# A change to a kernel

A Trainium2 kernel in raw Bass. Each change is traced through the code before it is run; then its result is given, and at the end why.

## The inputs

The reference program's inputs, by name, type and shape:

~~~text
x: float32 [32, 256, 256]
ctx_1024: float32 [32, 77, 256]
L0_xattn_Wk: float32 [256, 256]
L0_xattn_Wv: float32 [256, 256]
L0_xattn_bv: float32 [256]
L0_xattn_Wq: float32 [256, 256]
L0_xattn_bq: float32 [256]
L0_xattn_Wo: float32 [256, 256]
L0_xattn_bo: float32 [256]
L0_ffn_norm_w: float32 [256]
L0_ffn_Wg: float32 [8, 256]
L0_ffn_Wq: float32 [256, 256]
L0_ffn_Wk: float32 [8, 256, 256]
L0_ffn_Wv: float32 [8, 256, 256]
L0_ffn_Wf: float32 [8, 256, 256]
L0_ffn_gnorm_w: float32 [256]
L0_ffn_Wo: float32 [256, 256]
~~~

## The kernel

This version passes the check below. Parts that the changes do not touch are left out, as marked.

~~~python
from contextlib import ExitStack
import concourse.bass as bass
from concourse import mybir
ALU = mybir.AluOpType
ACT = mybir.ActivationFunctionType
F32 = mybir.dt.float32
I32 = mybir.dt.int32
AX = mybir.AxisListType.X
P = 128
B, T, D = 32, 256, 256
K = 77
E, HEADS, HD = 8, 4, 64
TPB = T // P
KT = D // P
NT = B * T // P
EPS = 1e-5
ISQ = D ** -0.5
GN = 1.0 / 8.0
REG = B * T + P
NCH = 2 * B * T // P + E - 1
EVEN = NCH - NCH % 2
PADROW = E * REG
NG = B // 2
TG = 2 * TPB
WPC = KT * E * 3 * D // NG
RW = 2 * D + 4
CB_, CN_, CE_, CU_ = 2 * D, 2 * D + 1, 2 * D + 2, 2 * D + 3
NOUT = 3 * B * T + P
def wait(eng, sem, count):
    if isinstance(count, int) and count <= 0:
        return
    eng.wait_ge(sem, count)
def turns(eng, first, lo, hi, last, body, per=2):
    for b in range(first, lo):
        body(b, b % per)
    with eng.Fori(lo // per, hi // per) as i:
        for u in range(per):
            body(i * per + u, u)
    for b in range(hi, last):
        body(b, b % per)
def hold(eng, sem):
    eng.sem_inc(sem, 1)
def within(b, lo, hi):
    return not isinstance(b, int) or lo <= b < hi
def upto(count):
    return min(count, NCH) if isinstance(count, int) else count
def ahead(count):
    return min(count, 2 * NG) if isinstance(count, int) else count
def xattn_gsa_moe(nc, x, ctxT, wk, wq, wv, woT, bqc, bvc, bo, nwc, wqgT, wfkvT, gwc, fwoT, out):
    with ExitStack() as ctx:
        def sb(name, shape, dt=F32):
            return ctx.enter_context(nc.sbuf_tensor(name, shape, dt))
        S = {}
        def sem(*names):
            for n in names:
                S[n] = ctx.enter_context(nc.semaphore(n))
        rows_d = nc.dram_tensor("rows_d", [PADROW + E * P, RW], F32).ap()
        exp_d = nc.dram_tensor("exp_d", [NOUT, D], F32).ap()
        ps = ctx.enter_context(nc.psum_tensor("ps", [P, 8, 512], F32))
        X1 = sb("X1", [P, NT, D])
        W = sb("W", [P, KT, E * 3 * D])
        GW = sb("GW", [P, KT, D])
# ... lines 63 to 65 left out
        cumT = sb("cumT", [P, P])
        halves = sb("halves", [P, 2])
        ones = sb("ones", [P, P])
        mhalf = sb("mhalf", [P, TG])
        BNT = sb("BNT", [P, NT, 2])
        D21 = sb("D21", [P, NT])
        RW1 = sb("RW1", [P, NT])
        RW2 = sb("RW2", [P, NT])
        RWT = sb("RWT", [P, NT])
        vtmp = sb("vtmp", [P, 3, KT])
        gcol = sb("gcol", [P, KT])
        PADR = sb("PADR", [P, RW])
        MACC = sb("MACC", [P, 2, 2, E])
        eoff = sb("eoff", [P, E])
        cio = sb("cio", [P, NCH])
        CNTI = sb("CNTI", [P, E], I32)
        NCI = sb("NCI", [P, E], I32)
        NCF = sb("NCF", [P, E])
        CEND = sb("CEND", [P, E])
        COEF = sb("COEF", [P, E])
        GE = sb("GE", [P, E, NCH])
        ECOL = sb("ECOL", [P, NCH])
        ECOLB = sb("ECOLB", [P, NCH])
        RTAB = sb("RTAB", [P, NCH])
        ETI = sb("ETI", [P, NCH], I32)
        RTI = sb("RTI", [P, NCH], I32)
        PDF = sb("PDF", [P, E])
        PDI = sb("PDI", [P, E], I32)
        keep, phase = ctx, ExitStack()
        ctx = phase
        wtmp = sb("wtmp", [P, 4, KT, D])
# ... lines 97 to 101 left out
        WQG = sb("WQG", [P, KT, D + E])
        MS1 = sb("MS1", [P, KT])
        MSN = sb("MSN", [P, KT])
        XS = sb("XS", [P, 2, TG, D])
        wrev = sb("wrev", [P, TG, E])
        CTX = sb("CTX", [P, 2, KT, 2, K])
        KQ = sb("KQ", [P, 2, 3, 2, K])
        VO = sb("VO", [P, 2, 2, D])
# ... lines 110 to 113 left out
        XNT = sb("XNT", [P, 2, TPB, KT, P])
        SS = sb("SS", [P, TG, K])
        MX = sb("MX", [P, TG])
        SM = sb("SM", [P, TG, K])
        PR = sb("PR", [P, TG, K + 1])
        RI = sb("RI", [P, TG])
        PT = sb("PT", [K + 1, TG, P])
# ... lines 121 to 126 left out
        ROW = sb("ROW", [P, 2, TG, RW])
        YT = sb("YT", [P, 2, TPB, KT, P])
        AQ = sb("AQ", [P, 2, TPB, D])
        EQ = sb("EQ", [P, 2, TPB, D])
        LQ = sb("LQ", [P, 2, TPB, D])
# ... lines 132 to 134 left out
        KEY = sb("KEY", [P, 2, TG])
        SEL = sb("SEL", [P, 2, TG, E])
        L2 = sb("L2", [P, TG, E])
        LG = sb("LG", [P, TG, E])
        MASK = sb("MASK", [P, 2, 3, E])
        POSK = sb("POSK", [P, 2, TG, E])
        IDF = sb("IDF", [P, 2, TG])
        IDX = sb("IDX", [P, 2, 2 * TG], I32)
        phase.close()
        ctx = keep
        X = sb("X", [P, 2, RW])
        META = sb("META", [P, 2, 4])
        IDO = sb("IDO", [P, 2, 1], I32)
        XT = sb("XT", [P, 2, 4, P])
        AB = sb("AB", [P, 2 * D])
        LN_ = sb("LN_", [P, 2 * D])
        LS = sb("LS", [P, 2, 2 * D])
        SG = sb("SG", [P, D])
        EG = sb("EG", [P, D])
        KV = sb("KV", [P, 2, 2, HEADS, HD])
        DEC = sb("DEC", [P, 2, D])
        EN = sb("EN", [P, D])
        EF = sb("EF", [P, 2, 2, 2])
        SIN = sb("SIN", [P, 2, D])
        SLA = sb("SLA", [P, 2, D])
        KST = sb("KST", [P, 2, 4, P])
        MSK = sb("MSK", [P, 2, P])
        RM = sb("RM", [P, 2, P])
        SEGL = sb("SEGL", [P, 2, 1])
        CONT = sb("CONT", [P, 2, 1])
        FAC = sb("FAC", [P, 2, 2])
        AM = sb("AM", [P, 2, HEADS, P])
        QTM = sb("QTM", [P, 2, 2, P])
        SP_ = sb("SP_", [P, 2, 2, 2, 2, HD])
        ST = sb("ST", [P, 2, 2, 2, HD])
        HK = sb("HK", [P, 2, 2, P])
        OKD = sb("OKD", [P, D])
        MXO = sb("MXO", [P, HEADS])
        SBO = sb("SBO", [P, D])
        EO = sb("EO", [P, D])
        SMO = sb("SMO", [P, HEADS])
        RIN = sb("RIN", [P, 2, HEADS])
        QVG = sb("QVG", [P, D])
        QVGT = sb("QVGT", [P, 2, 2, P])
        QVM = sb("QVM", [P, 2, 2, P])
        TM = sb("TM", [P, 2, HEADS, P])
        OV = sb("OV", [P, 2, D])
        OC = W[:, 0, 0:16 * D].rearrange("p (u k t d) -> p u k t d", u=4, k=2, t=TPB)
        OM = W[:, 0, 16 * D:18 * D].rearrange("p (t d) -> p t d", t=TPB)
        SQS = W[:, 0, 18 * D:20 * D].rearrange("p (t d) -> p t d", t=TPB)
        OS = W[:, 1, 0:4 * D].rearrange("p (u t d) -> p u t d", u=2, t=TPB)
        OT = W[:, 1, 4 * D:8 * D].rearrange("p (u t k n) -> p u t k n", u=2, t=TPB, k=KT)
        FO = W[:, 1, 8 * D:16 * D].rearrange("p (u t d) -> p u t d", u=4, t=TPB)
        SQ = sb("SQ", [P, 2, TPB])
# ... lines 189 to 194 left out
        sem("m1c", "vo_cb", "kq_ps", "kq", "vo_ps", "vo", "bn1", "stat1", "ve1", "rstd1", "xnT_ps", "xnT", "s_ps", "soft",
            "p", "sump", "ri", "pT_ps", "pT", "attn_ps", "x1", "bn2", "stat2", "ve2", "comb", "y", "yT_ps", "yT", "qg_ps",
            "lg", "siga", "sigb", "lsq", "rowq", "route", "d21", "cbcn", "ce", "macc", "rank_ps", "idx", "base", "turn")
        sem("tab", "tables", "zero", "states0")
        sem("xT_ps", "xT", "fk_ps", "seg_ps", "v_ps", "ab", "ex", "ln", "ls", "sg", "eg", "kk", "vv", "g_ps",
            "dec", "en", "ef", "sin", "seg", "last", "sla", "kT_ps", "kT", "msk", "rm", "segl",
            "cont", "fac", "a_ps", "am", "qtm", "h_ps", "sp", "st", "hk_ps", "hk", "ok_ps", "okd", "mxo", "sbo",
            "eo", "smo", "rin", "qvg", "qvgT_ps", "qvgT", "qvm", "t_ps", "tm", "ov_ps", "ov", "ido")
        sem("seg2", "seg3", "rwd", "rwe", "rw", "om", "os", "sq", "ve3", "rs3", "osT_ps", "osT", "fo_ps", "fo")
        block = ctx.enter_context(nc.Block())
        def phase_a_over(eng):
            for name, per in (("rank_ps", 1), ("attn_ps", 2), ("qg_ps", 2), ("s_ps", 2), ("pT_ps", 1), ("xnT", 2), ("yT", 2),
                              ("pT", 1), ("siga", 4), ("sigb", 4), ("idx", 1), ("rowq", 2), ("ri", 1), ("cbcn", 1),
                              ("ce", 1), ("d21", 1)):
                eng.wait_ge(S[name], per * NG)
            eng.wait_ge(S["base"], 1)
            eng.wait_ge(S["macc"], 2 * NG)
            eng.wait_ge(S["comb"], 2 * NG)
            for u in range(2):
                eng.wait_ge(S[f"d_scat{u}"], 64 * NG)
        @block.sync
        def _(sp):
            for i, w_ in enumerate((wk, wq, wv, woT)):
                sp.dma_start(wtmp[:, i], w_.rearrange("(k p) n -> p k n", p=P)).then_inc(S["d_w0"], 16)
            sp.dma_start(vtmp[:, 0], bqc).then_inc(S["d_w0"], 16)
            sp.dma_start(vtmp[:, 1], bvc).then_inc(S["d_w0"], 16)
# ... lines 221 to 223 left out
            before, before2 = sp.alloc_register("before"), sp.alloc_register("before2")
            def load(m, u):
                if isinstance(m, int):
                    nb, nx = m - 1, 2 * m - 2
                else:
                    sp.reg_add(before, m, -1)
                    sp.reg_mul(before2, before, 2)
                    nb, nx = before, before2
                wait(sp, S["xnT_ps"], nx)
                sp.dma_start(XS[:, u].rearrange("p (b t) d -> p b (t d)", b=2),
                             x[bass.ds(m * 2 * T, 2 * T), :].rearrange("(b p t) d -> p b (t d)", b=2, t=TPB))\
                    .then_inc(S[f"d_xs{u}"], 16)
                for x2 in range(2):
                    sp.dma_start(X1[:, bass.ds(m * TG + x2 * TPB, TPB), :],
                                 x[bass.ds(m * 2 * T + x2 * T, T), :].rearrange("(p t) d -> p t d", t=TPB))\
                        .then_inc(S[f"d_x{u}"], 16)
                wait(sp, S["kq_ps"], nb)
                wait(sp, S["vo_ps"], nb)
                sp.dma_start(CTX[:, u], ctxT[bass.ds(m * P, P), :].rearrange("p (k b n) -> p k b n", k=KT, b=2))\
                    .then_inc(S[f"d_c{u}"], 16)
            load(0, 0)
            load(1, 1)
            sp.dma_start(gcol[:, :], gwc).then_inc(S["d_w2"], 16)
            sp.dma_start(GW[:, :, :], fwoT.rearrange("(k p) n -> p k n", p=P)).then_inc(S["d_w2"], 16)
            turns(sp, 2, 4, NG, NG, load)
            sp.wait_ge(S["zero"], 3)
            for i in range(E):
                sp.dma_start(rows_d[PADROW + i * P:PADROW + (i + 1) * P, :], PADR[:, :]).then_inc(S["d_pad"], 16)
            sp.wait_ge(S["tables"], 1)
            for e in range(E):
                r = sp.value_load(PDI[0:1, e:e + 1], min_val=0, max_val=PADROW)
                sp.dma_start(rows_d[bass.ds(r, P), :], PADR[:, :]).then_inc(S["d_padw"], 16)
            sp.wait_ge(S["d_pad"], 16 * E)
            sp.wait_ge(S["d_padw"], 16 * E)
            phase_a_over(sp)
            used, added = sp.alloc_register("used"), sp.alloc_register("added")
            def row(c, u):
                if isinstance(c, int):
                    nu, na = c - 1, 2 * c - 2
                else:
                    sp.reg_add(used, c, -1)
                    sp.reg_mul(added, used, 2)
                    nu, na = used, added
                r = sp.value_load(RTI[0:1, bass.ds(c, 1)], min_val=0, max_val=PADROW + (E - 1) * P)
                wait(sp, S["xT_ps"], nu)
                wait(sp, S["seg"], nu)
                wait(sp, S["seg2"], nu)
                wait(sp, S["seg3"], na)
                sp.dma_start(X[:, u, :], rows_d[bass.ds(r, P), :]).then_inc(S[f"d_row{u}"], 16)
            turns(sp, 0, 4, EVEN, NCH, row)
            sp.wait_ge(S["d_o0"], 16 * ((NCH + 1) // 2))
            sp.wait_ge(S["d_o1"], 16 * (NCH // 2))
            def pair(b, u):
                if isinstance(b, int):
                    nu = b - 3
                else:
                    sp.reg_add(used, b, -3)
                    nu = used
                wait(sp, S["os"], nu)
                for k in range(2):
                    sp.dma_start(OC[:, u, k], exp_d[bass.ds(b * T + k * B * T, T), :]
                                 .rearrange("(p t) d -> p t d", t=TPB)).then_inc(S[f"d_oc{u}"], 16)
            turns(sp, 0, 4, B, B, pair, 4)
        @block.gpsimd
        def _(g):
            i_ = lambda t, pat, base, cm: nc.gpsimd.iota(t, pat, base=base, channel_multiplier=cm,
                                                         allow_small_or_imprecise_dtypes=True).then_inc(S["iota"], 1)
            g.memset(ident[:, :], 0.0).then_inc(S["cmem"], 1)
            g.memset(triM[:, :], 1.0).then_inc(S["cmem"], 1)
            g.memset(triS[:, :], 1.0).then_inc(S["cmem"], 1)
            g.memset(cumT[:, :], GN).then_inc(S["cmem"], 1)
            g.memset(ones[:, :], 1.0).then_inc(S["cmem"], 1)
            g.memset(mhalf[:, :], -0.5).then_inc(S["cmem"], 1)
            g.wait_ge(S["cmem"], 6)
            sel = lambda t, op, cm, st, fill: g.affine_select(
                out=t, in_=t, compare_op=op, fill=fill, base=0, pattern=[[st, P]], channel_multiplier=cm)\
                .then_inc(S["csel"], 1)
            sel(ident[:, :], ALU.not_equal, 1, -1, 1.0)
            i_(wrev[:, :, :], [[0, TG], [-1, E]], E, 0)
            i_(eoff[:, :], [[REG, E]], 0, 0)
            i_(BNT[:, :, 1], [[T, B], [1, TPB]], B * T, TPB)
            i_(BNT[:, :, 0], [[1, B], [0, TPB]], 0, 0)
            i_(MACC[:, 0, 0, :], [[REG // P, E]], 0, 0)
            i_(cio[:, :], [[1, NCH]], 0, 0)
            sel(triM[:, :], ALU.is_ge, -1, 1, 0.0)
            sel(triS[:, :], ALU.is_gt, -1, 1, 0.0)
            sel(cumT[:, :], ALU.is_ge, -1, 1, 0.0)
            g.memset(PADR[:, :], 0.0).then_inc(S["zero"], 1)
            g.wait_ge(S["zero"], 1)
            g.memset(PADR[:, CB_:CB_ + 1], -0.5).then_inc(S["zero"], 1)
            i_(PADR[:, CN_:CN_ + 1], [[0, 1]], 3 * B * T, 1)
            g.memset(ROW[:, :, :, CU_:CU_ + 1], 0.0).then_inc(S["cmem"], 1)
            g.wait_ge(S["iota"], 7)
            g.wait_ge(S["zero"], 2)
            g.wait_ge(S["cmem"], 7)
            g.memset(PADR[:, CU_:CU_ + 1], 0.0).then_inc(S["zero"], 1)
            def pair(i, u):
                def at(k):
                    return i - k, (u + k) % 2, within(i, k, NG + k)
                m, w, on = at(0)
                if on:
                    wait(g, S["soft"], 3 * m - 5)
                    wait(g, S["stat1"], m + 1)
                    hold(g, S["turn"])
                    g.tensor_scalar(VE1[:, :], MV1[:, w, :, 1], 1.0, EPS, ALU.mult, ALU.add).then_inc(S["ve1"], 1)
                    wait(g, S["ve1"], m + 1)
                    g.tensor_tensor(RS1[:, w, :], VE1[:, :], mhalf[:, :], ALU.pow).then_inc(S["rstd1"], 1)
                m, w, on = at(3)
                if on:
                    wait(g, S["macc"], 2 * m)
                    wait(g, S["rank_ps"], m - 1)
                    wait(g, S["route"], 15 * m + 13)
                    g.tensor_tensor(MACC[:, w, 1, :], MACC[:, w, 0, :], MASK[:, 0, 1, :], ALU.add).then_inc(S["macc"], 1)
                m, w, on = at(2)
                if on:
                    wait(g, S[f"d_scat{w}"], 64 * (m - w))
                    hold(g, S["turn"])
                    g.tensor_copy(ROW[:, w, :, CB_:CN_ + 1], BNT[:, bass.ds(m * TG, TG), :]).then_inc(S["cbcn"], 1)
                m, w, on = at(3)
                if on:
# ... lines 344 to 348 left out
                if on:
                    wait(g, S["route"], 15 * m + 4)
                    hold(g, S["turn"])
                    g.tensor_scalar(ROW[:, w, :, CE_], KEY[:, 0, :], -1.0, float(E), ALU.mult, ALU.add)\
                        .then_inc(S["ce"], 1)
                    wait(g, S["route"], 15 * m + 7)
                    g.tensor_tensor(D21[:, bass.ds(m * TG, TG)], M2v[:, :], M1v[:, :], ALU.subtract)\
                        .then_inc(S["d21"], 1)
                    wait(g, S["cbcn"], m + 1)
                    wait(g, S["ce"], m + 1)
                    wait(g, S["idx"], m + 1)
                    for x2 in range(2):
                        wait(g, S["y"], 2 * m + 1 + x2)
                        wait(g, S["rowq"], 2 * m + 1 + x2)
                        hold(g, S["turn"])
# ... lines 364 to 374 left out
                if on:
# ... lines 376 to 382 left out
                    wait(g, S["ve2"], 2 * m + 2)
                    g.tensor_tensor(CO2[:, w, :], VE2[:, :], mhalf[:, :], ALU.pow).then_inc(S["comb"], 1)
                    wait(g, S["comb"], 2 * m + 1)
                    g.tensor_tensor(MB2[:, w, :], NM2[:, :], CO2[:, w, :], ALU.mult).then_inc(S["comb"], 1)
            turns(g, 0, 6, NG, NG + 3, pair)
            def chunk(c, u):
                def at(k):
                    return c - k, (u + k) % 2, within(c, k, NCH + k)
# ... lines 391 to 405 left out
                if on:
# ... lines 407 to 417 left out
                    g.tensor_tensor(META[:, w, 1:2], ECOL[:, bass.ds(m, 1)], X[:, w, CE_:CE_ + 1], ALU.subtract)\
                        .then_inc(S["seg2"], 1)
                    wait(g, S["seg2"], m + 1)
                    hold(g, S["turn"])
                    g.tensor_scalar(META[:, w, 2:3], META[:, w, 1:2], 0.0, -float(B * T), ALU.is_equal, ALU.mult)\
                        .then_inc(S["seg3"], 1)
                    wait(g, S["seg3"], 2 * m + 1)
                    g.tensor_tensor(META[:, w, 1:2], META[:, w, 2:3], X[:, w, CN_:CN_ + 1], ALU.add)\
                        .then_inc(S["seg3"], 1)
                m, w, on = at(3)
                if on:
                    wait(g, S["ov"], m + 1)
                    wait(g, S["ido"], m + 1)
                    wait(g, S[f"d_o{1 - w}"], 8 * (m + 1 - (1 - w)))
                    hold(g, S["turn"])
                    g.indirect_dma_start(exp_d, bass.IndirectOffsetOnAxis(ap=IDO[:, w, :], axis=0),
                                         OV[:, w, :], None).then_inc(S[f"d_o{w}"], 16)
                m, w, on = at(0)
                if on:
                    wait(g, S["segl"], m + 2)
# ... lines 438 to 447 left out
                    wait(g, S["ok_ps"], m - 1)
                    g.tensor_tensor(QTM[:, w], XT[:, w, 2:4, :],
                                    RM[:, w].unsqueeze(1).broadcast_to([P, 2, P]), ALU.mult).then_inc(S["qtm"], 1)
                m, w, on = at(2)
                if on:
                    wait(g, S["seg3"], 2 * m + 2)
                    wait(g, S[f"d_o{w}"], 8 * (m - w))
                    hold(g, S["turn"])
                    g.tensor_copy(IDO[:, w, :], META[:, w, 1:2])\
                        .then_inc(S["ido"], 1)
            phase_a_over(g)
            g.wait_ge(S["tables"], 1)
            g.wait_ge(S["segl"], 1)
            g.wait_ge(S["ef"], 1)
            g.wait_ge(S["states0"], 3)
            turns(g, 0, 6, EVEN, NCH + 3, chunk)
            def final(b, u):
                w = u % 2
                wait(g, S["fo"], 2 * b - 2)
                wait(g, S["sq"], 2 * b + 2)
                hold(g, S["turn"])
                g.tensor_scalar(VE3[:, w], SQ[:, w], 1.0 / D, EPS, ALU.mult, ALU.add).then_inc(S["ve3"], 1)
                wait(g, S["ve3"], b + 1)
                g.tensor_tensor(RS3[:, w, :], VE3[:, w], mhalf[:, 0:TPB], ALU.pow).then_inc(S["rs3"], 1)
            turns(g, 0, 4, B, B, final, 4)
        @block.tensor
        def _(pe):
# ... lines 475 to 487 left out
            for eb in range(KT):
                last = mm(ps[:, 3, 0:D], vtmp[:, 1, eb:eb + 1].broadcast_to([P, P]), wtmp[:, 3, eb, :],
                          start=(eb == 0), stop=(eb == KT - 1))
            last.then_inc(S["m_ps"], 1)
            pe.wait_ge(S["m1"], 2)
            pe.wait_ge(S["m2"], 1)
# ... lines 494 to 496 left out
                def at(k):
                    return i - k, (u + k) % 2, within(i, k, NG + k)
# ... lines 499 to 619 left out
            def expert(m, w):
                pe.reg_mov(nexte[w], pe.value_load(ETI[0:1, bass.ds(m, 1)], min_val=0, max_val=E - 1))
            def expert_of(w):
                return pe.snap(nexte[w], min_val=0, max_val=E - 1)
            def chunk(c, u):
                def at(k):
                    return c - k, (u + k) % 2, within(c, k, NCH + k)
# ... lines 627 to 746 left out
            def final(b, u):
                w = u % 2
                if within(b, 0, B):
                    wait(pe, S["osT"], b - 1)
                    wait(pe, S["os"], b + 1)
                    for t in range(TPB):
                        for k in range(KT):
                            last = tr(ps[:, w, (t * KT + k) * P:(t * KT + k + 1) * P], OS[:, w, t, k * P:(k + 1) * P])
                    last.then_inc(S["osT_ps"], 1)
                if within(b, 1, B + 1):
                    m, v = b - 1, 1 - w
                    wait(pe, S["fo"], 2 * m - 2)
                    wait(pe, S["osT"], m + 1)
                    for t in range(TPB):
                        for k in range(KT):
                            last = mm(ps[:, 2 + v, t * D:(t + 1) * D], OT[:, v, t, k, :], GW[:, k, :],
                                      start=(k == 0), stop=(k == KT - 1))
                    last.then_inc(S["fo_ps"], 1)
            turns(pe, 0, 4, B, B + 1, final, 4)
        @block.scalar
        def _(act):
            A = nc.scalar.activation
            act.preload_act_table_set("natural_log_exp_and_others")
            act.wait_ge(S["m_ps"], 1)
            A(wb[:, :], ps[:, 2, 0:KT], ACT.Copy).then_inc(S["wb"], 1)
            act.wait_ge(S["m1c"], 2)
# ... lines 773 to 775 left out
            def pair(i, u):
                def at(k):
                    return i - k, (u + k) % 2, within(i, k, NG + k)
                def q_of(x2):
                    return ps[:, 5:7, 0:D] if x2 == 0 else ps[:, 0:2, 0:D]
                def logsig(m, x2, ab):
                    wait(act, S["sig" + ab], 4 * m)
                    wait(act, S["qg_ps"], 2 * m + 1 + x2)
                    A(AQ[:, x2], q_of(x2), ACT.Abs).then_inc(S["sig" + ab], 1)
                def exp_abs(m, x2, ab):
                    wait(act, S["rowq"], 2 * m - 1 + x2)
                    wait(act, S["sig" + ab], 4 * m + 1)
                    A(EQ[:, x2], AQ[:, x2], ACT.Exp, scale=-1.0).then_inc(S["sig" + ab], 1)
                def ln1p(m, x2, ab):
                    wait(act, S["lsq"], 2 * m - 1 + x2)
                    wait(act, S["sig" + ab], 4 * m + 2)
                    A(LQ[:, x2], EQ[:, x2], ACT.Ln, bias=1.0).then_inc(S["sig" + ab], 1)
                def sigmoid(m, x2, ab):
                    wait(act, S["lsq"], 2 * m + 1 + x2)
                    A(EQ[:, x2], AQ[:, x2], ACT.Exp).then_inc(S["sig" + ab], 1)
                def normed(m, w, x2):
                    wait(act, S[f"d_scat{w}"], 64 * (m - w))
                    wait(act, S["comb"], 2 * m + 2)
                    hold(act, S["turn"])
                    for t in range(TPB):
                        j = x2 * TPB + t
                        last = A(ROW[:, w, j, 0:D], X1[:, bass.ds(m * TG + j, 1), :].rearrange("p a d -> p (a d)"),
                                 ACT.Identity, bias=MB2[:, w, j:j + 1], scale=CO2[:, w, j:j + 1])
                    last.then_inc(S["y"], 1)
# ... lines 805 to 841 left out
                m, w, on = at(3)
                if on:
                    sigmoid(m, 1, "b")
                m, w, on = at(2)
                if on:
                    normed(m, w, 0)
                    normed(m, w, 1)
# ... lines 849 to 855 left out
                if on:
                    wait(act, S["sump"], m)
                    wait(act, S["pT_ps"], m)
                    wait(act, S["soft"], 3 * m + 3)
                    A(PR[:, :, 0:K], SM[:, :, :], ACT.Exp, scale=ISQ).then_inc(S["p"], 1)
                m, w, on = at(2)
                if on:
# ... lines 863 to 870 left out
            def chunk(c, u):
                def at(k):
                    return c - k, (u + k) % 2, within(c, k, NCH + k)
                m, w, on = at(1)
                if on:
                    wait(act, S["kk"], m)
                    wait(act, S["ls"], m + 1)
                    A(SG[:, :], LS[:, w, D:2 * D], ACT.Exp).then_inc(S["sg"], 1)
                m, w, on = at(0)
                if on:
# ... lines 881 to 895 left out
                if on:
                    wait(act, S["smo"], m)
                    wait(act, S["sbo"], m + 1)
                    A(EO[:, :], SBO[:, :], ACT.Exp).then_inc(S["eo"], 1)
                m, w, on = at(1)
                if on:
# ... lines 902 to 924 left out
                if on:
                    wait(act, S["ab"], m + 1)
                    A(AB[:, :], AB[:, :], ACT.Exp, scale=-1.0).then_inc(S["ex"], 1)
                    wait(act, S["ls"], m)
                    wait(act, S["ex"], m + 1)
                    A(LN_[:, :], AB[:, :], ACT.Ln, bias=1.0).then_inc(S["ln"], 1)
            phase_a_over(act)
            act.wait_ge(S["states0"], 3)
            turns(act, 0, 6, EVEN, NCH + 2, chunk)
            act.wait_ge(S["d21"], NG)
            A(RWT[:, :], D21[:, :], ACT.Exp).then_inc(S["rwe"], 1)
            def final(b, u):
                w = u % 2
                if within(b, 0, B):
                    wait(act, S["fo_ps"], b - 1)
                    wait(act, S["osT_ps"], b + 1)
                    A(OT[:, w], ps[:, w, :].rearrange("p (t k n) -> p t k n", t=TPB, k=KT), ACT.Copy)\
                        .then_inc(S["osT"], 1)
                    wait(act, S["ve3"], b - 1)
                    wait(act, S["os"], b + 1)
                    wait(act, S["sq"], 2 * b)
                    for t in range(TPB):
                        A(SQS[:, t], OS[:, w, t, :], ACT.Square, accum_out=SQ[:, w, t:t + 1]).then_inc(S["sq"], 1)
                if within(b, 3, B + 3):
                    m, v = b - 3, (u + 1) % 4
                    wait(act, S["fo"], 2 * m + 2)
                    act.dma_start(out[bass.ds(m * T, T), :].rearrange("(p t) d -> p t d", t=TPB), FO[:, v])\
                        .then_inc(S[f"d_out{v}"], 16)
# ... lines 953 to 956 left out
        def _(dve):
            V = nc.vector
# ... lines 959 to 962 left out
            dve.wait_ge(S["csel"], 4)
            V.tensor_scalar(cumT[0:64, :], cumT[0:64, :], GN, None, ALU.subtract).then_inc(S["cumT"], 1)
            dve.wait_ge(S["d_w1"], 16 * 2)
            for k in range(KT):
                V.tensor_scalar(WQG[:, k, :], WQG[:, k, :], vtmp[:, 2, k:k + 1], None, ALU.mult)\
                    .then_inc(S["foldq"], 1)
            dve.wait_ge(S["m_ps"], 1)
            V.tensor_reduce(MS1[:, :], ps[:, 0, :].rearrange("p (k n) -> p k n", k=KT), AX, ALU.add)\
                .then_inc(S["m1c"], 1)
            V.tensor_copy(M2[:, :, :], ps[:, 1, :].rearrange("p (k n) -> p k n", k=KT)).then_inc(S["m2"], 1)
            dve.wait_ge(S["m1c"], 1)
            V.tensor_scalar(MSN[:, :], MS1[:, :], -1.0 / D, None, ALU.mult).then_inc(S["m1c"], 1)
            V.tensor_tensor(CBc[:, :], ps[:, 3, 0:D], bob[:, :], ALU.add).then_inc(S["cb"], 1)
            dve.wait_ge(S["cb"], 1)
            for w in range(2):
                V.tensor_copy(VO[64:P, w], CBc[64:P, :].unsqueeze(1).broadcast_to([P - 64, 2, D]))\
                    .then_inc(S["vo_cb"], 1)
            dve.wait_ge(S["iota"], 7)
            def bc(ap, n):
                return ap.unsqueeze(2).broadcast_to([P, ap.shape[1], n])
            def pair(i, u):
                def at(k):
                    return i - k, (u + k) % 2, within(i, k, NG + k)
                lg = LG[:, :, :]
                def x1_of(m, j):
                    return X1[:, bass.ds(m * TG + j, 1), :].rearrange("p a d -> p (a d)")
                def x1(m, x2, bank):
                    wait(dve, S["attn_ps"], 2 * m + 2 - x2)
                    for t in range(TPB):
                        j = x2 * TPB + t
                        last = V.scalar_tensor_tensor(out=x1_of(m, j), in0=ps[:, bank, t * D:(t + 1) * D],
                                                      scalar=RI[:, j:j + 1], in1=x1_of(m, j), op0=ALU.mult, op1=ALU.add)
                    last.then_inc(S["x1"], 1)
                def bn1(m, w, x2):
                    wait(dve, S[f"d_x{w}"], 16 * (m - w) + 32)
                    wait(dve, S["stat1"], m)
                    hold(dve, S["turn"])
                    for t in range(TPB):
                        j = x2 * TPB + t
                        V.bn_stats(BN1[:, j, :], x1_of(m, j)).then_inc(S["bn1"], 1)
                def lsq(m, x2, ab):
                    wait(dve, S["sig" + ab], 4 * m + 3)
                    q = ps[:, 5:7, 0:D] if x2 == 0 else ps[:, 0:2, 0:D]
                    V.scalar_tensor_tensor(out=AQ[:, x2], in0=q, scalar=0.0, in1=LQ[:, x2],
                                           op0=ALU.min, op1=ALU.subtract).then_inc(S["lsq"], 1)
                def rowq(m, w, x2, ab):
                    wait(dve, S["sig" + ab], 4 * m + 4)
                    q = ps[:, 5:7, 0:D] if x2 == 0 else ps[:, 0:2, 0:D]
                    V.tensor_tensor(ROW[:, w, x2 * TPB:(x2 + 1) * TPB, D:2 * D], q, EQ[:, x2], ALU.mult)\
                        .then_inc(S["rowq"], 1)
                def routed(m, k):
                    wait(dve, S["route"], 15 * m + k)
# ... lines 1015 to 1144 left out
            def step(ins):
                ins.then_inc(S["tab"], 1)
                tab[0] += 1
            def settle():
                dve.wait_ge(S["tab"], tab[0])
# ... lines 1150 to 1193 left out
            def chunk(c, u):
                def at(k):
                    return c - k, (u + k) % 2, within(c, k, NCH + k)
# ... lines 1197 to 1204 left out
                if on:
# ... lines 1206 to 1208 left out
                    wait(dve, S["okd"], m + 1)
                    V.tensor_reduce(MXO[:, :], heads(OKD[:, :]), AX, ALU.max).then_inc(S["mxo"], 1)
                    wait(dve, S["eo"], m)
                    wait(dve, S["mxo"], m + 1)
# ... lines 1213 to 1221 left out
                if on:
                    wait(dve, S["rin"], m + 1)
                    wait(dve, S[f"d_o{w}"], 8 * (m - w))
                    wait(dve, S["ov_ps"], m + 1)
                    V.tensor_tensor(heads(OV[:, w]), heads(ps[:, 2, 0:D]), bc(RIN[:, w, :], HD), ALU.mult)\
                        .then_inc(S["ov"], 1)
                m, w, on = at(2)
                if on:
# ... lines 1230 to 1234 left out
                if on:
                    wait(dve, S["qvm"], m - 1)
                    wait(dve, S["qtm"], m - 1)
                    wait(dve, S["segl"], m + 1)
                    V.tensor_scalar(RM[:, w], sg, SEGL[:, 1 - w, :], None, ALU.is_equal).then_inc(S["rm"], 1)
                    V.scalar_tensor_tensor(out=MSK[:, w], in0=sg, scalar=META[:, w, 0:1], in1=triM[:, :],
                                           op0=ALU.is_equal, op1=ALU.mult).then_inc(S["msk"], 1)
                m, w, on = at(2)
                if on:
                    V.tensor_reduce(SMO[:, :], heads(EO[:, :]), AX, ALU.add).then_inc(S["smo"], 1)
                    wait(dve, S["t_ps"], m - 1)
                    wait(dve, S["qvm"], m - 1)
# ... lines 1247 to 1255 left out
                if on:
                    wait(dve, S["smo"], m + 1)
                    V.reciprocal(RIN[:, w, :], SMO[:, :]).then_inc(S["rin"], 1)
                m, w, on = at(1)
                if on:
# ... lines 1261 to 1263 left out
                    for h in range(2):
                        q = slice(HD * h, HD * h + HD)
                        V.scalar_tensor_tensor(
                            out=ST[q, :, :, h, :].rearrange("p a k d -> p (a k) d"),
                            in0=SP_[q, w, :, :, h, :].rearrange("p a k d -> p (a k) d"), scalar=CONT[q, w, :],
                            in1=ps[q, 2, 0:256].rearrange("p (a d) -> p a d", a=4),
                            op0=ALU.mult, op1=ALU.add).then_inc(S["st"], 1)
                    wait(dve, S["msk"], m + 1)
                    wait(dve, S["ok_ps"], m - 1)
# ... lines 1273 to 1293 left out
            dve.wait_ge(S["d_w2"], 16 * 2)
            for k in range(KT):
                V.tensor_scalar(GW[:, k, :], GW[:, k, :], gcol[:, k:k + 1], None, ALU.mult).then_inc(S["foldg"], 1)
            dve.wait_ge(S["rwe"], 1)
            V.tensor_scalar(RW1[:, :], RWT[:, :], 1.0, None, ALU.add).then_inc(S["rwd"], 1)
            dve.wait_ge(S["rwd"], 1)
            V.reciprocal(RW1[:, :], RW1[:, :]).then_inc(S["rw"], 1)
            dve.wait_ge(S["rw"], 1)
            V.tensor_tensor(RW2[:, :], RWT[:, :], RW1[:, :], ALU.mult).then_inc(S["rw"], 1)
            dve.wait_ge(S["rw"], 2)
            def final(b, u):
                w = u % 2
                if within(b, 0, B):
                    wait(dve, S["om"], b)
                    wait(dve, S["os"], b)
                    wait(dve, S[f"d_oc{u}"], 8 * (b - u) + 32)
                    for t in range(TPB):
                        last = V.tensor_scalar(OM[:, t, :], OC[:, u, 1, t, :], RW2[:, bass.ds(b * TPB + t, 1)],
                                               None, ALU.mult)
                    last.then_inc(S["om"], 1)
                    wait(dve, S["sq"], 2 * b - 2)
                    wait(dve, S["osT_ps"], b - 1)
                    wait(dve, S["om"], b + 1)
                    for t in range(TPB):
                        last = V.scalar_tensor_tensor(out=OS[:, w, t, :], in0=OC[:, u, 0, t, :],
                                                      scalar=RW1[:, bass.ds(b * TPB + t, 1)], in1=OM[:, t, :],
                                                      op0=ALU.mult, op1=ALU.add)
                    last.then_inc(S["os"], 1)
                if within(b, 2, B + 2):
                    m, v = b - 2, (u + 2) % 4
                    wait(dve, S[f"d_out{v}"], 4 * (m - v))
                    wait(dve, S["rs3"], m + 1)
                    wait(dve, S["fo_ps"], m + 1)
                    for t in range(TPB):
                        V.scalar_tensor_tensor(
                            out=FO[:, v, t, :], in0=ps[:, 2 + w, t * D:(t + 1) * D], scalar=RS3[:, w, t:t + 1],
                            in1=X1[:, bass.ds(m * TPB + t, 1), :].rearrange("p a d -> p (a d)"),
                            op0=ALU.mult, op1=ALU.add).then_inc(S["fo"], 1)
            turns(dve, 0, 8, B, B + 2, final, 4)
_INS = ['x', 'ctxT', 'wk', 'wq', 'wv', 'woT', 'bqc', 'bvc', 'bo', 'nwc', 'wqgT', 'wfkvT', 'gwc', 'fwoT']
def kernel(x, ctx_1024, L0_xattn_Wk, L0_xattn_Wv, L0_xattn_bv, L0_xattn_Wq, L0_xattn_bq, L0_xattn_Wo, L0_xattn_bo,
# ... lines 1335 to 1338 left out
    def col(v):
        return np.asarray(v).reshape(KT, P).T
# ... lines 1341 to 1352 left out
    for name in _INS:
        a = np.ascontiguousarray(data[name])
        arrays[f"in_{name}"] = a
        args.append(nc.dram_tensor(f"in_{name}", a.shape, mybir.dt.from_np(a.dtype), kind="ExternalInput").ap())
    args.append(nc.dram_tensor("out_0", (B * T, D), F32, kind="ExternalOutput").ap())
# ... lines 1358 to 1361 left out
~~~

## The check

Each version is built for the chip and then run in the instruction-level simulator with its race detector on. The run must end, and the outputs must be finite and agree with the reference within bounds. A version can fail by a data race, a semaphore race, a deadlock, NaN or inf, wrong values, a read of memory that it has not written, or a refusal by the build. The simulator fills memory that was never written with NaN and refuses most reads of bytes that still belong to an earlier tile.

## Change 1, to the kernel above

~~~diff
--- before.py
+++ after.py
@@ -25,7 +25,7 @@
 WPC = KT * E * 3 * D // NG
 RW = 2 * D + 4
 CB_, CN_, CE_, CU_ = 2 * D, 2 * D + 1, 2 * D + 2, 2 * D + 3
-NOUT = 3 * B * T + P
+NOUT = B * T + P
 def wait(eng, sem, count):
     if isinstance(count, int) and count <= 0:
         return
@@ -66,12 +66,10 @@
         cumT = sb("cumT", [P, P])
         halves = sb("halves", [P, 2])
         ones = sb("ones", [P, P])
+        minus = sb("minus", [P, 1])
         mhalf = sb("mhalf", [P, TG])
         BNT = sb("BNT", [P, NT, 2])
         D21 = sb("D21", [P, NT])
-        RW1 = sb("RW1", [P, NT])
-        RW2 = sb("RW2", [P, NT])
-        RWT = sb("RWT", [P, NT])
         vtmp = sb("vtmp", [P, 3, KT])
         gcol = sb("gcol", [P, KT])
         PADR = sb("PADR", [P, RW])
@@ -143,7 +141,7 @@
         phase.close()
         ctx = keep
         X = sb("X", [P, 2, RW])
-        META = sb("META", [P, 2, 4])
+        META = sb("META", [P, 2, 6])
         IDO = sb("IDO", [P, 2, 1], I32)
         XT = sb("XT", [P, 2, 4, P])
         AB = sb("AB", [P, 2 * D])
@@ -179,10 +177,10 @@
         QVM = sb("QVM", [P, 2, 2, P])
         TM = sb("TM", [P, 2, HEADS, P])
         OV = sb("OV", [P, 2, D])
-        OC = W[:, 0, 0:16 * D].rearrange("p (u k t d) -> p u k t d", u=4, k=2, t=TPB)
-        OM = W[:, 0, 16 * D:18 * D].rearrange("p (t d) -> p t d", t=TPB)
+        WGT = sb("WGT", [P, 2, 1])
+        DEN = sb("DEN", [P, 1])
+        OC = W[:, 0, 0:8 * D].rearrange("p (u t d) -> p u t d", u=4, t=TPB)
         SQS = W[:, 0, 18 * D:20 * D].rearrange("p (t d) -> p t d", t=TPB)
-        OS = W[:, 1, 0:4 * D].rearrange("p (u t d) -> p u t d", u=2, t=TPB)
         OT = W[:, 1, 4 * D:8 * D].rearrange("p (u t k n) -> p u t k n", u=2, t=TPB, k=KT)
         FO = W[:, 1, 8 * D:16 * D].rearrange("p (u t d) -> p u t d", u=4, t=TPB)
         SQ = sb("SQ", [P, 2, TPB])
@@ -195,17 +193,17 @@
         sem("m1c", "vo_cb", "kq_ps", "kq", "vo_ps", "vo", "bn1", "stat1", "ve1", "rstd1", "xnT_ps", "xnT", "s_ps", "soft",
             "p", "sump", "ri", "pT_ps", "pT", "attn_ps", "x1", "bn2", "stat2", "ve2", "comb", "y", "yT_ps", "yT", "qg_ps",
             "lg", "siga", "sigb", "lsq", "rowq", "route", "d21", "cbcn", "ce", "macc", "rank_ps", "idx", "base", "turn")
-        sem("tab", "tables", "zero", "states0")
+        sem("tab", "tables", "zero", "states0", "d_zero", "wt", "den", "wgt")
         sem("xT_ps", "xT", "fk_ps", "seg_ps", "v_ps", "ab", "ex", "ln", "ls", "sg", "eg", "kk", "vv", "g_ps",
             "dec", "en", "ef", "sin", "seg", "last", "sla", "kT_ps", "kT", "msk", "rm", "segl",
             "cont", "fac", "a_ps", "am", "qtm", "h_ps", "sp", "st", "hk_ps", "hk", "ok_ps", "okd", "mxo", "sbo",
             "eo", "smo", "rin", "qvg", "qvgT_ps", "qvgT", "qvm", "t_ps", "tm", "ov_ps", "ov", "ido")
-        sem("seg2", "seg3", "rwd", "rwe", "rw", "om", "os", "sq", "ve3", "rs3", "osT_ps", "osT", "fo_ps", "fo")
+        sem("seg2", "seg3", "sq", "ve3", "rs3", "osT_ps", "osT", "fo_ps", "fo")
         block = ctx.enter_context(nc.Block())
         def phase_a_over(eng):
             for name, per in (("rank_ps", 1), ("attn_ps", 2), ("qg_ps", 2), ("s_ps", 2), ("pT_ps", 1), ("xnT", 2), ("yT", 2),
                               ("pT", 1), ("siga", 4), ("sigb", 4), ("idx", 1), ("rowq", 2), ("ri", 1), ("cbcn", 1),
-                              ("ce", 1), ("d21", 1)):
+                              ("ce", 1), ("d21", 1), ("wt", 1)):
                 eng.wait_ge(S[name], per * NG)
             eng.wait_ge(S["base"], 1)
             eng.wait_ge(S["macc"], 2 * NG)
@@ -245,7 +243,14 @@
             load(1, 1)
             sp.dma_start(gcol[:, :], gwc).then_inc(S["d_w2"], 16)
             sp.dma_start(GW[:, :, :], fwoT.rearrange("(k p) n -> p k n", p=P)).then_inc(S["d_w2"], 16)
-            turns(sp, 2, 4, NG, NG, load)
+            load(2, 0)
+            load(3, 1)
+            sp.wait_ge(S["zero"], 4)
+            for r in range(B * T // (8 * P)):
+                sp.dma_start(exp_d[r * 8 * P:(r + 1) * 8 * P, :].rearrange("(p r) d -> p (r d)", p=P),
+                             wtmp[:, :, :, :].rearrange("p i k d -> p (i k d)")).then_inc(S["d_zero"], 16)
+            sp.dma_start(exp_d[B * T:NOUT, :], wtmp[:, 0, 0, :]).then_inc(S["d_zero"], 16)
+            turns(sp, 4, 4, NG, NG, load)
             sp.wait_ge(S["zero"], 3)
             for i in range(E):
                 sp.dma_start(rows_d[PADROW + i * P:PADROW + (i + 1) * P, :], PADR[:, :]).then_inc(S["d_pad"], 16)
@@ -259,10 +264,10 @@
             used, added = sp.alloc_register("used"), sp.alloc_register("added")
             def row(c, u):
                 if isinstance(c, int):
-                    nu, na = c - 1, 2 * c - 2
+                    nu, na = c - 1, 3 * c - 3
                 else:
                     sp.reg_add(used, c, -1)
-                    sp.reg_mul(added, used, 2)
+                    sp.reg_mul(added, used, 3)
                     nu, na = used, added
                 r = sp.value_load(RTI[0:1, bass.ds(c, 1)], min_val=0, max_val=PADROW + (E - 1) * P)
                 wait(sp, S["xT_ps"], nu)
@@ -273,17 +278,17 @@
             turns(sp, 0, 4, EVEN, NCH, row)
             sp.wait_ge(S["d_o0"], 16 * ((NCH + 1) // 2))
             sp.wait_ge(S["d_o1"], 16 * (NCH // 2))
-            def pair(b, u):
+            def batch(b, u):
                 if isinstance(b, int):
-                    nu = b - 3
+                    nu = 2 * b - 6
                 else:
-                    sp.reg_add(used, b, -3)
+                    sp.reg_mul(used, b, 2)
+                    sp.reg_add(used, used, -6)
                     nu = used
-                wait(sp, S["os"], nu)
-                for k in range(2):
-                    sp.dma_start(OC[:, u, k], exp_d[bass.ds(b * T + k * B * T, T), :]
-                                 .rearrange("(p t) d -> p t d", t=TPB)).then_inc(S[f"d_oc{u}"], 16)
-            turns(sp, 0, 4, B, B, pair, 4)
+                wait(sp, S["sq"], nu)
+                sp.dma_start(OC[:, u], exp_d[bass.ds(b * T, T), :].rearrange("(p t) d -> p t d", t=TPB))\
+                    .then_inc(S[f"d_oc{u}"], 16)
+            turns(sp, 0, 4, B, B, batch, 4)
         @block.gpsimd
         def _(g):
             i_ = lambda t, pat, base, cm: nc.gpsimd.iota(t, pat, base=base, channel_multiplier=cm,
@@ -294,14 +299,15 @@
             g.memset(cumT[:, :], GN).then_inc(S["cmem"], 1)
             g.memset(ones[:, :], 1.0).then_inc(S["cmem"], 1)
             g.memset(mhalf[:, :], -0.5).then_inc(S["cmem"], 1)
-            g.wait_ge(S["cmem"], 6)
+            g.memset(minus[:, :], -1.0).then_inc(S["cmem"], 1)
+            g.wait_ge(S["cmem"], 7)
             sel = lambda t, op, cm, st, fill: g.affine_select(
                 out=t, in_=t, compare_op=op, fill=fill, base=0, pattern=[[st, P]], channel_multiplier=cm)\
                 .then_inc(S["csel"], 1)
             sel(ident[:, :], ALU.not_equal, 1, -1, 1.0)
             i_(wrev[:, :, :], [[0, TG], [-1, E]], E, 0)
             i_(eoff[:, :], [[REG, E]], 0, 0)
-            i_(BNT[:, :, 1], [[T, B], [1, TPB]], B * T, TPB)
+            i_(BNT[:, :, 1], [[T, B], [1, TPB]], 0, TPB)
             i_(BNT[:, :, 0], [[1, B], [0, TPB]], 0, 0)
             i_(MACC[:, 0, 0, :], [[REG // P, E]], 0, 0)
             i_(cio[:, :], [[1, NCH]], 0, 0)
@@ -311,12 +317,12 @@
             g.memset(PADR[:, :], 0.0).then_inc(S["zero"], 1)
             g.wait_ge(S["zero"], 1)
             g.memset(PADR[:, CB_:CB_ + 1], -0.5).then_inc(S["zero"], 1)
-            i_(PADR[:, CN_:CN_ + 1], [[0, 1]], 3 * B * T, 1)
-            g.memset(ROW[:, :, :, CU_:CU_ + 1], 0.0).then_inc(S["cmem"], 1)
+            i_(PADR[:, CN_:CN_ + 1], [[0, 1]], B * T, 1)
             g.wait_ge(S["iota"], 7)
             g.wait_ge(S["zero"], 2)
-            g.wait_ge(S["cmem"], 7)
             g.memset(PADR[:, CU_:CU_ + 1], 0.0).then_inc(S["zero"], 1)
+            g.wait_ge(S["m_ps"], 1)
+            g.memset(wtmp[:, :, :, :], 0.0).then_inc(S["zero"], 1)
             def pair(i, u):
                 def at(k):
                     return i - k, (u + k) % 2, within(i, k, NG + k)
@@ -357,6 +363,7 @@
                     wait(g, S["cbcn"], m + 1)
                     wait(g, S["ce"], m + 1)
                     wait(g, S["idx"], m + 1)
+                    wait(g, S["wt"], m + 1)
                     for x2 in range(2):
                         wait(g, S["y"], 2 * m + 1 + x2)
                         wait(g, S["rowq"], 2 * m + 1 + x2)
@@ -419,11 +426,13 @@
                         .then_inc(S["seg2"], 1)
                     wait(g, S["seg2"], m + 1)
                     hold(g, S["turn"])
-                    g.tensor_scalar(META[:, w, 2:3], META[:, w, 1:2], 0.0, -float(B * T), ALU.is_equal, ALU.mult)\
+                    wait(g, S["wgt"], m - 1)
+                    hold(g, S["turn"])
+                    g.tensor_scalar(META[:, w, 4:5], META[:, w, 1:2], 0.0, X[:, w, CU_:CU_ + 1], ALU.is_equal, ALU.max)\
                         .then_inc(S["seg3"], 1)
-                    wait(g, S["seg3"], 2 * m + 1)
-                    g.tensor_tensor(META[:, w, 1:2], META[:, w, 2:3], X[:, w, CN_:CN_ + 1], ALU.add)\
+                    g.tensor_scalar(META[:, w, 5:6], X[:, w, CU_:CU_ + 1], 1.0, 1.0, ALU.mult, ALU.add)\
                         .then_inc(S["seg3"], 1)
+                    g.tensor_copy(META[:, w, 2:3], X[:, w, CN_:CN_ + 1]).then_inc(S["seg3"], 1)
                 m, w, on = at(3)
                 if on:
                     wait(g, S["ov"], m + 1)
@@ -431,7 +440,7 @@
                     wait(g, S[f"d_o{1 - w}"], 8 * (m + 1 - (1 - w)))
                     hold(g, S["turn"])
                     g.indirect_dma_start(exp_d, bass.IndirectOffsetOnAxis(ap=IDO[:, w, :], axis=0),
-                                         OV[:, w, :], None).then_inc(S[f"d_o{w}"], 16)
+                                         OV[:, w, :], None, compute_op=ALU.add).then_inc(S[f"d_o{w}"], 16)
                 m, w, on = at(0)
                 if on:
                     wait(g, S["segl"], m + 2)
@@ -448,14 +457,20 @@
                     wait(g, S["ok_ps"], m - 1)
                     g.tensor_tensor(QTM[:, w], XT[:, w, 2:4, :],
                                     RM[:, w].unsqueeze(1).broadcast_to([P, 2, P]), ALU.mult).then_inc(S["qtm"], 1)
-                m, w, on = at(2)
-                if on:
-                    wait(g, S["seg3"], 2 * m + 2)
+                    wait(g, S["seg3"], 3 * m + 3)
+                    g.tensor_tensor(DEN[:, :], META[:, w, 5:6], minus[:, :], ALU.pow).then_inc(S["den"], 1)
+                    wait(g, S["den"], m + 1)
+                    wait(g, S["ov"], m - 1)
+                    g.tensor_tensor(WGT[:, w, :], META[:, w, 4:5], DEN[:, :], ALU.mult).then_inc(S["wgt"], 1)
+                m, w, on = at(2)
+                if on:
+                    wait(g, S["seg3"], 3 * m + 3)
                     wait(g, S[f"d_o{w}"], 8 * (m - w))
                     hold(g, S["turn"])
-                    g.tensor_copy(IDO[:, w, :], META[:, w, 1:2])\
+                    g.tensor_copy(IDO[:, w, :], META[:, w, 2:3])\
                         .then_inc(S["ido"], 1)
             phase_a_over(g)
+            g.wait_ge(S["d_zero"], 16 * (B * T // (8 * P) + 1))
             g.wait_ge(S["tables"], 1)
             g.wait_ge(S["segl"], 1)
             g.wait_ge(S["ef"], 1)
@@ -748,10 +763,10 @@
                 w = u % 2
                 if within(b, 0, B):
                     wait(pe, S["osT"], b - 1)
-                    wait(pe, S["os"], b + 1)
+                    wait(pe, S[f"d_oc{u}"], 4 * (b - u) + 16)
                     for t in range(TPB):
                         for k in range(KT):
-                            last = tr(ps[:, w, (t * KT + k) * P:(t * KT + k + 1) * P], OS[:, w, t, k * P:(k + 1) * P])
+                            last = tr(ps[:, w, (t * KT + k) * P:(t * KT + k + 1) * P], OC[:, u, t, k * P:(k + 1) * P])
                     last.then_inc(S["osT_ps"], 1)
                 if within(b, 1, B + 1):
                     m, v = b - 1, 1 - w
@@ -842,6 +857,9 @@
                 m, w, on = at(3)
                 if on:
                     sigmoid(m, 1, "b")
+                    wait(act, S["cbcn"], m + 1)
+                    wait(act, S["d21"], m + 1)
+                    A(ROW[:, w, :, CU_], D21[:, bass.ds(m * TG, TG)], ACT.Exp).then_inc(S["wt"], 1)
                 m, w, on = at(2)
                 if on:
                     normed(m, w, 0)
@@ -931,8 +949,6 @@
             phase_a_over(act)
             act.wait_ge(S["states0"], 3)
             turns(act, 0, 6, EVEN, NCH + 2, chunk)
-            act.wait_ge(S["d21"], NG)
-            A(RWT[:, :], D21[:, :], ACT.Exp).then_inc(S["rwe"], 1)
             def final(b, u):
                 w = u % 2
                 if within(b, 0, B):
@@ -941,10 +957,9 @@
                     A(OT[:, w], ps[:, w, :].rearrange("p (t k n) -> p t k n", t=TPB, k=KT), ACT.Copy)\
                         .then_inc(S["osT"], 1)
                     wait(act, S["ve3"], b - 1)
-                    wait(act, S["os"], b + 1)
                     wait(act, S["sq"], 2 * b)
                     for t in range(TPB):
-                        A(SQS[:, t], OS[:, w, t, :], ACT.Square, accum_out=SQ[:, w, t:t + 1]).then_inc(S["sq"], 1)
+                        A(SQS[:, t], OC[:, u, t, :], ACT.Square, accum_out=SQ[:, w, t:t + 1]).then_inc(S["sq"], 1)
                 if within(b, 3, B + 3):
                     m, v = b - 3, (u + 1) % 4
                     wait(act, S["fo"], 2 * m + 2)
@@ -1223,7 +1238,9 @@
                     wait(dve, S["rin"], m + 1)
                     wait(dve, S[f"d_o{w}"], 8 * (m - w))
                     wait(dve, S["ov_ps"], m + 1)
-                    V.tensor_tensor(heads(OV[:, w]), heads(ps[:, 2, 0:D]), bc(RIN[:, w, :], HD), ALU.mult)\
+                    wait(dve, S["wgt"], m + 1)
+                    V.scalar_tensor_tensor(out=heads(OV[:, w]), in0=heads(ps[:, 2, 0:D]), scalar=WGT[:, w, :],
+                                           in1=bc(RIN[:, w, :], HD), op0=ALU.mult, op1=ALU.mult)\
                         .then_inc(S["ov"], 1)
                 m, w, on = at(2)
                 if on:
@@ -1294,31 +1311,8 @@
             dve.wait_ge(S["d_w2"], 16 * 2)
             for k in range(KT):
                 V.tensor_scalar(GW[:, k, :], GW[:, k, :], gcol[:, k:k + 1], None, ALU.mult).then_inc(S["foldg"], 1)
-            dve.wait_ge(S["rwe"], 1)
-            V.tensor_scalar(RW1[:, :], RWT[:, :], 1.0, None, ALU.add).then_inc(S["rwd"], 1)
-            dve.wait_ge(S["rwd"], 1)
-            V.reciprocal(RW1[:, :], RW1[:, :]).then_inc(S["rw"], 1)
-            dve.wait_ge(S["rw"], 1)
-            V.tensor_tensor(RW2[:, :], RWT[:, :], RW1[:, :], ALU.mult).then_inc(S["rw"], 1)
-            dve.wait_ge(S["rw"], 2)
             def final(b, u):
                 w = u % 2
-                if within(b, 0, B):
-                    wait(dve, S["om"], b)
-                    wait(dve, S["os"], b)
-                    wait(dve, S[f"d_oc{u}"], 8 * (b - u) + 32)
-                    for t in range(TPB):
-                        last = V.tensor_scalar(OM[:, t, :], OC[:, u, 1, t, :], RW2[:, bass.ds(b * TPB + t, 1)],
-                                               None, ALU.mult)
-                    last.then_inc(S["om"], 1)
-                    wait(dve, S["sq"], 2 * b - 2)
-                    wait(dve, S["osT_ps"], b - 1)
-                    wait(dve, S["om"], b + 1)
-                    for t in range(TPB):
-                        last = V.scalar_tensor_tensor(out=OS[:, w, t, :], in0=OC[:, u, 0, t, :],
-                                                      scalar=RW1[:, bass.ds(b * TPB + t, 1)], in1=OM[:, t, :],
-                                                      op0=ALU.mult, op1=ALU.add)
-                    last.then_inc(S["os"], 1)
                 if within(b, 2, B + 2):
                     m, v = b - 2, (u + 2) % 4
                     wait(dve, S[f"d_out{v}"], 4 * (m - v))
~~~

### Trace

1. The hunks, in order.
- NOUT shrinks to B*T+P = 8320 rows.
- `minus` [P,1] is added and RW1, RW2, RWT go. META gets 6 columns; WGT and DEN are new; OC loses its k axis; OM and OS go.
- Semaphores: d_zero, wt, den, wgt added; rwd, rwe, rw, om, os removed. `phase_a_over` gains wt.
- sync: nine DMAs zero exp_d from `wtmp`; `row` counts seg3 by 3; `pair` becomes `batch`, waiting on sq.
- gpsimd: cmem order, BNT and PADR bases, memset of wtmp, wt wait, META/DEN/WGT arithmetic, accumulating scatter, d_zero wait.
- tensor: transposes OC. scalar: exp into ROW's CU_, Square from OC. vector: weighted OV, and the combine removed.

2. Sizes of the zeroing. B*T/(8*P) = 8192/1024 = 8 DMAs, plus one for rows 8192..8319. The view `(p r) d -> p (r d)` is [128, 2048]; wtmp is 4*2*256 = 2048 per partition. Total increment is 9*16 = 144, and gpsimd waits for 16*(8+1) = 144. The counts and shapes fit.

3. Is wtmp free when it is memset? `g.wait_ge(S["m_ps"], 1)` follows the matmul over `wtmp[:, 3, eb, :]`, the last printed reader. Matmuls complete in program order, so earlier PE readers are done too. Lines 475 to 487 are left out. The DMA reads wait for `zero` 4, given by this memset. The source is ready for the DMAs.

4. Counts of constants. cmem: six memsets plus `minus` give 7; the ROW memset is gone, so the final total stays 7. iota still totals 7. zero reaches 4, and the later wait for 3 is already met. `minus` is ordered before gpsimd's own wait for 7.

5. Loads. Formerly `turns(sp, 2, 4, ...)` ran load(2,0), load(3,1); now both are explicit and the loop begins at 4. `zero` 4 needs m_ps only, which the printed lines put ahead of the pairs, so no cycle appears.

6. When do the zeroing DMAs finish relative to reuse of wtmp? wtmp is the first tensor allocated after `ctx = phase`. `phase.close()` ends it, and `X = sb("X", [P, 2, RW])` is the first tensor allocated afterwards. X takes 2*516*4 = 4128 bytes of the 8192 bytes per partition that wtmp held, if the stack is refilled from the same point. `phase_a_over` exists for just this overlay: it waits even for the d_scat DMAs that read ROW.
So who waits for d_zero? Only gpsimd: `g.wait_ge(S["d_zero"], ...)`, after its own `phase_a_over(g)`. The list in `phase_a_over` gained wt and not d_zero.

7. Follow sync. After load(15) it waits for zero, tables, d_pad 128, d_padw 128, then `phase_a_over(sp)`. All gpsimd increments among these precede its d_zero wait in program order; the other engines never wait for d_zero. Then row(0,0): nu = -1 and na = -3, so every wait is skipped, and `sp.dma_start(X[:, 0, :], ...)` is issued. row(1,1) has nu = 0 and skips as well. Thus X slots 0 and 1 are written over bytes that the nine DMAs read, and no wait for `d_zero` precedes these writes on sync.

8. Could the queue supply the order? d_pad and d_padw are issued later on the same queue and are waited for. The Trainium skill's page on DMA (DMA: Bandwidth & Descriptors) says a later descriptor's completion implies that earlier ones on that engine's queue have finished reading. On silicon that makes an actual overwrite improbable, as do the many batches in between. The same page also says that the ordering an author has is the completion semaphore. A detector that follows semaphores sees a DRAM-bound read of wtmp unordered with the write of X.

9. Accumulating scatter. Chunk m even waits d_o1 for 8m, the m/2 odd chunks before it; m odd waits d_o0 for 8(m+1). The same slot is awaited through IDO's wait 8(m-w). So for m = 0, 1, 2 the additions run one after another. Within a chunk tokens belong to one expert; pad rows use B*T+p, distinct. No duplicated index arises.

10. Weights. First choice: max(1, u)/(1+u) with u = exp(second minus first) at most 1; second: max(0, u)/(1+u). They equal the removed RW1 and RW2. PADR has u = 0, giving 0 or 1, and lands in the spare rows. META columns 4 and 5 are rewritten after wgt m-1, which covers chunk m-2. seg3 3c-3 releases X of chunk c-2 after its third increment. WGT is guarded by ov m-1 and wgt m+1.

11. ROW's CU_: scalar waits cbcn m+1, which followed `d_scat{w}` 64*(m-w), so the slot is free; d21 m+1 supplies D21; the scatter waits wt m+1. A cycle through the vector engine's route steps would lie in left-out lines (pair is partly left out).

12. Tail. batch b waits sq 2b-6: b = 4 needs 2, both Squares of batch 0, and scalar had already waited osT_ps 1, so PE's reads are done too. PE waits d_oc{u} 4(b-u)+16: b = 0 gives 16, b = 4 gives 32, b = 31 (u = 3) gives 128 = 8*16. Scalar's OC read is ordered through osT_ps. Space falls: 768 bytes leave, about 32 arrive.

13. Weighing. Arithmetic, counts and final stage hold in the printed code. The remaining fault is the write of X over wtmp with no wait for d_zero on sync. It is met at row(0) if the detector does not credit queue order. Forecast: a data race, with some chance of passing through that queue order.

Verdict before the run: it fails with a data race (chance of passing: 36 in 100).

### Result

The version was refused by the build.

~~~text
negative_wait: it waits on a semaphore against a negative constant, or a register that may be negative, for which a chip waits for ever: leave such a wait out: ['SP_added', 'SP_used']
loaded_wait: it waits on a semaphore against a value that is loaded from memory and that nothing bounds; a chip waits for ever on a negative one: load it with value_load(min_val=, max_val=), which asserts them, or wait against max(value, 0): ['SP_added', 'SP_used']
~~~

## Trying a fix

The build refuses two waits on sync: `SP_used` and `SP_added` may be negative. At run time they cannot be: `batch` enters its loop at b = 4, where 2 * 4 - 6 = 2. But change 1 computes this in place: `sp.reg_add(used, used, -6)` makes `used` its own source. If the check keeps one bound per register, each pass through that line lowers it by 6, so no lower bound remains; `row` shares `used` and derives `added` from it, which likely explains why both are named. Before the change, `used` was only c - 1 or b - 3. A repair can form 2b - 6 without a self-reference. Computing b - 3 first and doubling it into `added`, as `load` does with `before` and `before2`, supplies that without a new register. No other printed sync helper updates a register from itself.

~~~diff
--- before.py
+++ after.py
@@ -283,7 +283,7 @@
                     nu = 2 * b - 6
                 else:
-                    sp.reg_mul(used, b, 2)
-                    sp.reg_add(used, used, -6)
-                    nu = used
+                    sp.reg_add(used, b, -3)
+                    sp.reg_mul(added, used, 2)
+                    nu = added
                 wait(sp, S["sq"], nu)
                 sp.dma_start(OC[:, u], exp_d[bass.ds(b * T, T), :].rearrange("(p t) d -> p t d", t=TPB))\
~~~

With c and b at least 4 in the loops, `used` is at least 1 and `added` at least 2, each formed from another value. The count stays 2b - 6, and `row` no longer needs either register when `batch` runs. The refusal should go. It hid the run: `X` may still race with the zeroing DMAs' reads of `wtmp`, unless order within a ring covers it, and the new `wt` wait could close a cycle through left-out lines. Chance of passing: 70 in 100.

The patched version passed the check.

The run confirms that the bound can now be shown and that no later fault stops this version in the simulator; it was not run on a chip. The patch changes no count and gives up no overlap. Every register count was already positive at run time, so the patch only lets the build show what held before; it removes no fault that a chip would meet. The try's "refuses two waits" is inexact: two registers are named, and five printed waits take them, on `xT_ps`, `seg`, `seg2`, `seg3` and `sq`.

## Why change 1 failed

The rule is that a wait count held in a register must be provably non-negative, from the writes that form it and not only from the values that occur. The first message states the requirement; that the builder judges a register over all its writes is likely, and the run agrees with it. The second message speaks of a value loaded from memory, but the printed writes form both registers from loop indices; both messages went with the one patch.

Before the change, each write to the shared registers took another value as its source: a loop index plus a constant, or a multiple of that result. Loops that start at index 4 then gave every register count a lower bound. The repair restores that form and makes the bound provable.

On a chip. The build refuses this version, so no program exists and nothing reaches a chip.

The trace in hindsight. Step 12 is right in its values but missed the fault. It evaluated "b = 4 needs 2" and closed the wait on its value, without asking how `sp.reg_add(used, used, -6)` forms that value in a register. Step 13 repeated the omission when it said that counts and the final stage hold, and its forecast left out a refusal by the build. Step 1 noted only that `batch` waits on sq.



Steps 6 to 8 and 13 rested the forecast on X overlaying wtmp with no wait for `d_zero` on sync. The patched version keeps that arrangement and passed with the race detector on, so the predicted race did not show. Within one ring a later packet's write does come after an earlier packet's read, so step 8 was wrong to give queue order no weight beyond silicon. Ring order alone orders nothing across engines, and the run does not show whether ring order or the layout explains the pass. The pass therefore does not prove the overlay safe on a chip (not run).

To carry over. When a change computes a wait count in a register, check that the builder can bound it from the form of every write to that register as well as from its actual values. An in-place subtraction in a register that a wait uses deserves suspicion even when each real count is positive.
